# A change to a kernel

A Trainium2 kernel in Tile. Each change is traced through the code before it is run; then its result is given, and at the end why.

## The inputs

From the reference program:

~~~python
kernel_name = 'mk_flamingo_gated_d1_seqx_r4_651f52'
~~~

The reference program's inputs, by name, type and shape:

~~~text
x: float32 [8, 256, 512]
ctx_2048: float32 [8, 256, 512]
g_xattn: float32 [1]
g_ffn: float32 [1]
L0_xattn_encoding: float32 [2, 1, 1, 512, 16]
L0_xattn_Wq: float32 [256, 256]
L0_xattn_bq: float32 [256]
L0_xattn_Wk: float32 [256, 256]
L0_xattn_bk: float32 [256]
L0_xattn_Wv: float32 [256, 256]
L0_xattn_bv: float32 [256]
L0_xattn_Wm: float32 [256, 256]
L0_xattn_bm: float32 [256]
L0_ffn_gate_w: float32 [512, 8]
L0_ffn_w0: float32 [8, 512, 1024]
L0_ffn_w1: float32 [8, 512, 1024]
L0_ffn_wo: float32 [8, 1024, 512]
L0_ffn_decoder_segment_ids: int32 [4, 512]
L0_ffn_decoder_positions: int32 [4, 512]
~~~

## The kernel

This version passes the check below. Parts that the changes do not touch are left out, as marked.

~~~python
from contextlib import ExitStack
import concourse.bass as bass
import concourse.tile as tile
from concourse import mybir
from concourse.masks import make_identity
from concourse._compat import with_exitstack
FP = mybir.dt.float32
AF = mybir.ActivationFunctionType
ALU = mybir.AluOpType
AX = mybir.AxisListType
PSUM = bass.MemoryType.PSUM
P = 128
B, C, N = 8, 256, 512
H, HD = 16, 16
HG = P // HD
NG = H // HG
SLOT = 32
NS = P // SLOT
CC = C // P
NCH = N // P
UNITS = 2 * NG
E, M = 8, 1024
DC = N // P
MC = M // P
NT = B * CC
TOK = B * C
EPS = 1e-5
CAP = 544
HALF = CAP // 2
CT = CAP // P
AHEAD, EARLY, LATE = 6, 432, 160
CAPS = [EARLY + LATE] + [CAP] * (E - 1)
ROWS = -(-max(c + -(-(TOK - c) // P) * P for c in CAPS) // P) * P
ROW = N + 1 + E
NOBODY = 1 << 20
I32 = mybir.dt.int32
SGN, MASK, BQ, BQ2, BK, BK2, BM, GATES, REV, NCOLS = 0, 1, 9, 11, 13, 15, 17, 19, 21, 29
NOVER = -(-(TOK - CAP) // P)
@with_exitstack
def gated_cross_attention_moe(
# ... lines 41 to 52 left out
    cols: bass.AP,
    gate_w: bass.AP,
    w0: bass.AP,
    w1: bass.AP,
    wo: bass.AP,
    out: bass.AP,
):
    nc = tc.nc
    const = ctx.enter_context(tc.tile_pool(name="const", bufs=1))
    keep = ctx.enter_context(tc.tile_pool(name="keep", bufs=1))
    xres = {}
    taken = keep.tile([P, E], FP, tag="taken", name="taken")
    all_tiles = [P, E, NOVER]
    there = keep.tile(all_tiles, FP, tag="there", name="there")
    lefts = keep.tile(all_tiles, FP, tag="lefts", name="lefts")
    n_over = keep.tile([P, 1], FP, tag="n_over", name="n_over")
    n_over_i = keep.tile([P, 1], I32, tag="n_over_i", name="n_over_i")
    ident = const.tile([P, P], FP, tag="ident", name="ident")
    make_identity(nc, ident)
    neg_half = const.tile([P, CC], FP, tag="neg_half", name="neg_half")
    nc.gpsimd.memset(neg_half, -0.5)
    col = const.tile([P, NCOLS], FP, tag="col", name="col")
    tg = const.tile([P, 2], FP, tag="tg", name="tg")
    tbm = const.tile([P, CC], FP, tag="tbm", name="tbm")
    gw = const.tile([P, DC, E], FP, tag="gw", name="gw")
    rev_w = col[:, REV : REV + E].unsqueeze(1).to_broadcast([P, CC, E])
    def steps(name, n, first, step, down=0):
        whole = const.tile([P, n], I32, tag=f"{name}_i", name=f"{name}_i")
        nc.gpsimd.iota(whole, [[step, n]], base=first, channel_multiplier=down)
        t = const.tile([P, n], FP, tag=name, name=name)
        nc.gpsimd.tensor_copy(t, whole)
        return t, whole
    base = steps("base", E, 0, ROWS)[0]
    over = const.tile([P, E, NOVER], FP, tag="over", name="over")
    step = steps("step", NOVER, 0, P)[0]
    for e in range(E):
        nc.gpsimd.tensor_scalar(over[:, e, :], step, float(e * ROWS + CAPS[e]), None, ALU.add)
    ahead = steps("ahead", E * NOVER, E * NOVER, -1)[0]
    experts = steps("experts", E, 0, 1)[0]
    row = steps("row", 1, 0, 0, 1)[0]
    number = steps("number", NT, 0, P, 1)[1]
    before = const.tile([P, P], FP, tag="before", name="before")
    nc.gpsimd.memset(before, 1.0)
    nc.gpsimd.affine_select(before, before, [[1, P]], ALU.is_gt, 0.0, base=0, channel_multiplier=-1)
    ones = const.tile([P, P], FP, tag="ones", name="ones")
    nc.gpsimd.memset(ones, 1.0)
    nc.gpsimd.tensor_copy(taken, base)
    spare = const.tile([P, 2, NS], FP, tag="spare", name="spare")
    nc.gpsimd.memset(spare, 0.0)
    for par in range(2):
        nc.gpsimd.affine_select(
            spare[:, par, :],
            spare[:, par, :],
            [[-SLOT, NS]],
            ALU.not_equal,
            1.0,
            base=-HD * (1 - par),
            channel_multiplier=1,
        )
    spare_col = const.tile([P, 2], FP, tag="spare_col", name="spare_col")
    nc.vector.tensor_reduce(spare_col, spare, AX.X, ALU.add)
    half_col = const.tile([P, 2], FP, tag="half_col", name="half_col")
    dram = ctx.enter_context(tc.tile_pool(name="dram", bufs=1, space=bass.MemoryType.DRAM))
    rows = dram.tile([E * ROWS, ROW], FP, tag="rows", name="rows")
    out_rows = out.rearrange("b c n -> (b c) n")
    class Norm:
        def __init__(self, pool, part, srcs):
            self.srcs = srcs
            self.mv = pool.tile([P, CC, 2], FP, tag="mv" + part, name="mv")
            self.st = [pool.tile([P, 6], FP, tag=f"st{part}{c}", name="st") for c in range(CC)]
            self.rstd = pool.tile([P, CC], FP, tag="rstd" + part, name="rstd")
            self.less = pool.tile([P, CC], FP, tag="less" + part, name="less")
            self.bias = pool.tile([P, CC], FP, tag="bias" + part, name="bias")
        def stats(self, c):
            nc.vector.bn_stats(self.st[c], self.srcs[c])
            nc.vector.bn_aggr(self.mv[:, c, :], self.st[c])
        def scales(self):
            nc.gpsimd.tensor_scalar(self.rstd, self.mv[:, :, 1], EPS, None, ALU.add)
            nc.gpsimd.tensor_tensor(self.rstd, self.rstd, neg_half, ALU.pow)
            nc.gpsimd.tensor_scalar(self.less, self.mv[:, :, 0], -1.0, None, ALU.mult)
            nc.gpsimd.tensor_tensor(self.bias, self.less, self.rstd, ALU.mult)
        def apply(self, eng, dst, c):
            less, rstd, bias = (t[:, c : c + 1] for t in (self.less, self.rstd, self.bias))
            if eng is nc.scalar:
                eng.activation(dst, self.srcs[c], AF.Identity, bias=bias, scale=rstd)
            else:
                eng.tensor_scalar(dst, self.srcs[c], less, rstd, ALU.add, ALU.mult)
    w_even = ctx.enter_context(tc.tile_pool(name="w_even", bufs=1))
    def load_matrix(pool, name, src, e):
        t = pool.tile([P, src.shape[1], src.shape[3]], FP, tag=name, name=name)
        nc.sync.dma_start(out=t, in_=src[bass.ds(e, 1)].rearrange("o c p m -> p (o c) m"))
        return t
    w0 = w0.rearrange("e (c p) m -> e c p m", p=P)
# ... lines 146 to 149 left out
    def matrices(e, pool):
        return tuple(load_matrix(pool, *m, e) for m in (("w0", w0), ("w1", w1), ("wo", wo)))
    def wait_for(ins, others, reason):
        for other in others:
            tc.add_manual_dep(
                ins,
                other.name,
                mybir.DependencyInfo(mybir.DependencyClass.Sync, mybir.DependencyReason.DATA),
                reason=reason,
            )
    def tiles_of(n_rows):
        return [(j, min(P, n_rows - j * P)) for j in range(-(-n_rows // P))]
    sent, groups = [], [0]
    class Rows:
        def __init__(self, pool, at, n_rows):
            self.n_rows, self.turned = n_rows, 0
            self.tiles = tiles_of(n_rows)
            self.xt = pool.tile([P, len(self.tiles), ROW], FP, tag="xt", name="xt")
            self.hT = pool.tile([P, DC, n_rows], FP, tag="hT", name="hT")
            for j, n in self.tiles:
                load = nc.sync.dma_start(
                    out=self.xt[:n, j, :], in_=rows[bass.ds(at + j * P, n), :]
                )
                wait_for(load.ins, scatters, "rows of every token")
            self.ids = [self.xt[:n, j, N : N + 1].bitcast(I32) for j, n in self.tiles]
        def turn(self, get, copy):
            if self.turned == len(self.tiles):
                return
            j, n = self.tiles[self.turned]
            self.turned += 1
            pt = get()
            for d in range(DC):
                nc.tensor.transpose(
                    pt[:, d * P : d * P + n], self.xt[:n, j, d * P : (d + 1) * P], ident[:n, :n]
# ... lines 184 to 187 left out
            )
        def turn_all(self, get, copy):
            while self.turned < len(self.tiles):
                self.turn(get, copy)
        def weights(self, e):
            return self.xt[:, :, N + 1 + e : N + 2 + e]
        def residuals(self, ys):
            self.ys = ys
            for y, at in zip(ys, self.ids):
                gather = nc.gpsimd.indirect_dma_start(
                    out=y[: at.shape[0], :],
                    out_offset=None,
                    in_=out_rows,
                    in_offset=bass.IndirectOffsetOnAxis(ap=at, axis=0),
                    bounds_check=TOK - 1,
                    oob_is_err=False,
                )
                wait_for(gather.ins, sent, "sums of the experts so far")
        def hidden(self, wg, wu, pool, sg_pool, blocks, get, later):
            self.act = pool.tile([P, MC, self.n_rows], FP, tag="act", name="act")
# ... lines 208 to 223 left out
        def gate(self, sg_pool, gu, mc, lo, step):
            sg = sg_pool.tile([P, step], FP, tag="sg", name="sg")
            nc.scalar.activation(sg, gu[0][:, :step], AF.Silu)
            nc.vector.tensor_tensor(
                self.act[:, mc, lo : lo + step], sg, gu[1][:, :step], ALU.mult
            )
        def project(self, wout, wt, get):
# ... lines 231 to 233 left out
            for j, n in self.tiles[-1:] + self.tiles[:-1]:
# ... lines 235 to 237 left out
                for mc in range(MC):
# ... lines 239 to 246 left out
                    if mc < MC - 1:
                        yield
                for i in range(parts):
                    part = y[:n, i * w : (i + 1) * w]
                    nc.vector.scalar_tensor_tensor(
# ... lines 252 to 257 left out
                    )
                scatter = nc.gpsimd.indirect_dma_start(
                    out=out_rows,
                    out_offset=bass.IndirectOffsetOnAxis(ap=self.ids[j], axis=0),
# ... lines 262 to 270 left out
    def at_once(fn, *args):
        fn(*args)
    with ExitStack() as fill:
        att, prep, ps_att = ExitStack(), ExitStack(), ExitStack()
        xp = att.enter_context(tc.tile_pool(name="att_x", bufs=3))
        wp = att.enter_context(tc.tile_pool(name="att_w", bufs=1))
        p1 = att.enter_context(tc.tile_pool(name="att_1", bufs=1))
        p2 = att.enter_context(tc.tile_pool(name="att_2", bufs=2))
        p4 = att.enter_context(tc.tile_pool(name="att_4", bufs=4))
        r1 = prep.enter_context(tc.tile_pool(name="prep_1", bufs=1, side="right"))
        r2 = prep.enter_context(tc.tile_pool(name="prep_2", bufs=2, side="right"))
        r4 = prep.enter_context(tc.tile_pool(name="prep_4", bufs=4, side="right"))
        ps_s = fill.enter_context(tc.tile_pool(name="ps_s", bufs=3, space=PSUM, side="right"))
        ps_1 = ps_att.enter_context(tc.tile_pool(name="ps_1", bufs=1, space=PSUM))
        nobody = wp.tile([P, ROW], FP, tag="nobody", name="nobody")
        nc.gpsimd.memset(nobody, 0.0)
        nc.gpsimd.memset(nobody[:, N : N + 1].bitcast(I32), NOBODY)
        vones = [
            wp.tile([P, NCH, H, 2 * HD], FP, tag=f"vones{i}", name=f"vones{i}") for i in range(2)
        ]
        for t in vones:
            nc.gpsimd.memset(t[:, :, :, HD:], 1.0)
        nms = [wp.tile([P, NCH, P], FP, tag=f"nm{par}", name=f"nm{par}") for par in range(2)]
        for t in nms:
            nc.gpsimd.memset(t, 0.0)
        def clear(e):
            at, rest = e * ROWS, CAPS[e] - CT * P
            nc.sync.dma_start(
                out=rows[at : at + CT * P, :].rearrange("(r p) c -> p r c", p=P),
                in_=nobody.unsqueeze(1).to_broadcast([P, CT, ROW]),
            )
            nc.sync.dma_start(out=rows[at + CT * P : at + CAPS[e], :], in_=nobody[:rest, :])
        def load_x(b):
            for c in range(CC):
                t = xp.tile([P, N], FP, tag=f"x{c}", name=f"x{b}_{c}")
                nc.sync.dma_start(out=t, in_=x[b, c * P : (c + 1) * P, :])
                xres[b * CC + c] = t
        def load_ctx(b):
            t = r2.tile([P, CC, N], FP, tag="ctx", name=f"ctx{b}")
            nc.sync.dma_start(out=t, in_=kv[b].rearrange("(c p) n -> p c n", p=P))
            return t
        def weight(name, src, shape, pool=r1):
            t = pool.tile(shape, FP, tag=name, name=name)
            nc.sync.dma_start(out=t, in_=src)
            return t
        def square(name, src, pool=r1):
            return weight(name, src.rearrange("(c p) o -> p c o", p=P), [P, CC, C], pool)
        ctxs = {}
        ctxs[0] = load_ctx(0)
        wk_s = square("wk", wk)
        load_x(0)
        nc.sync.dma_start(out=col, in_=cols)
        wq_s = square("wq", wq)
        f = weight("f", enc.rearrange("f p n -> p f n"), [P, 2, N])
        wv_s = square("wv", wv)
        bv_s = weight("bv", bv.rearrange("(g p) -> p g", p=P), [P, CC])
        wm_s = square("wm", wm, wp)
        nc.sync.dma_start(out=gw, in_=gate_w.rearrange("(c p) e -> p c e", p=P))
        nc.scalar.activation(tg, col[:, GATES : GATES + 2], AF.Tanh)
        nc.vector.tensor_scalar(f[:, 1, :], f[:, 1, :], col[:, SGN : SGN + 1], None, ALU.mult)
        for par in range(2):
            nc.vector.tensor_reduce(
                half_col[:, par : par + 1], col[:, MASK + par : MASK + HG : 2], AX.X, ALU.add
            )
        nc.vector.tensor_scalar(half_col, half_col, float(HD**0.5), None, ALU.mult)
        whole = slice(0, N)
        halves = slice(0, N // 2), slice(N // 2, N)
        banks = []
        def bank():
            if not banks:
                banks.append(ps_1.tile([P, N], FP, tag="m", name="m"))
            return banks[0]
        def run(todo):
            products = [t for t in todo if t[0] in matmuls]
            banks.clear()
            later = [fn(*args) for fn, args in sorted(products, key=lambda t: t[0] is not attend)]
            for fn in later:
                if fn:
                    fn()
            for fn, args in todo:
                if fn not in matmuls:
                    fn(*args)
        def full(fn, *args):
            run([(fn, (*args, h)) for h in range(2)])
        def alone(fn, *args):
            run([(fn, args)])
        def constant_bias():
            ps = bank()
            for c in range(CC):
                for g in range(NG):
                    nc.tensor.matmul(
                        ps[:, c : c + 1],
                        lhsT=wm_s[:, g, c * P : (c + 1) * P],
# ... lines 364 to 366 left out
                    )
            def later():
                nc.vector.tensor_tensor(tbm, ps[:, :CC], col[:, BM : BM + CC], ALU.add)
                nc.vector.tensor_scalar(tbm, tbm, tg[:, 0:1], None, ALU.mult)
            return later
        xns, straight, turned, qs, ks, keys = {}, {}, {}, {}, {}, {}
        qas, es, avs_, outs, ats, pays, logit = {}, {}, {}, {}, {}, {}, {}
        norms = {}
        def query_stats(b, c):
            if c == 0:
                norms[b] = Norm(p2, "q", [xres[b * CC + c2] for c2 in range(CC)])
            norms[b].stats(c)
        def query_norm(b):
            xns[b] = r1.tile([P, CC, N], FP, tag="xn", name=f"xn{b}")
            norms[b].scales()
            for c in range(CC):
                norms[b].apply(nc.gpsimd if b else nc.scalar, xns[b][:, c, :], c)
        def loads(b):
            load_x(b)
            ctxs[b] = load_ctx(b)
        def turn(b, name, g, cols):
            src, w, bias = (xns[b], wq_s, BQ) if name == "q" else (ctxs[b], wk_s, BK)
            ps = bank()[:, : cols.stop - cols.start]
            for c in range(CC):
                nc.tensor.matmul(
                    ps,
                    lhsT=w[:, c, g * P : (g + 1) * P],
# ... lines 394 to 397 left out
            def later():
                if cols.start == 0:
                    straight[b, name, g] = r4.tile([P, N], FP, tag="straight", name="straight")
                t = straight[b, name, g]
                nc.scalar.activation(
                    t[:, cols], ps, AF.Identity, bias=col[:, bias + g : bias + g + 1]
                )
                if cols.stop == N:
                    swapped = r4.tile([P, N], FP, tag="swapped", name="swapped")
                    for i in range(2):
                        nc.sync.dma_start(out=swapped[i::2, :], in_=t[1 - i :: 2, :])
                    turned[b, name, g] = swapped
            return later
        def rotate(b, name, g):
            eng = nc.vector if (b, name, g) == (0, "k", 0) else nc.gpsimd
            t, swapped = straight.pop((b, name, g)), turned.pop((b, name, g))
            a = r1.tile([P, N], FP, tag=f"a{name}", name="a")
            eng.tensor_tensor(a, t, f[:, 0, :], ALU.mult)
            eng.tensor_tensor(swapped, swapped, f[:, 1, :], ALU.mult)
            if name == "q":
                qs[b, g] = p1.tile([P, N], FP, tag=f"q{g}", name="q")
# ... lines 419 to 421 left out
            for par in range(2):
                t = p1.tile([P, N], FP, tag=f"k{g}{par}", name="k")
# ... lines 424 to 431 left out
                ks[UNITS * b + 2 * g + par] = t
        def values(b, mc, cols):
            ps = bank()[:, cols]
            for c in range(CC):
# ... lines 436 to 444 left out
            )
        def slot(j):
            return slice(j * SLOT, (j + 1) * SLOT)
        def spare_of(u):
            return HD * (1 - u % 2)
        def scores(u, i, jp):
            q, k = qs[u // UNITS, u // 2 % 2], ks[u]
            nm = nms[u % 2]
            ps = ps_s.tile([P, 2, N], FP, tag="s", name="s")
# ... lines 454 to 466 left out
        def turn_half(src, h, at=None):
            ps = bank()[:, halves[h if at is None else at]]
            for i in range(2):
                nc.tensor.transpose(ps[:, i * P : (i + 1) * P], src(2 * h + i), ident)
            return ps
        def lower(u, h):
            ps = turn_half(lambda i: nms[u % 2][:, i, :], h, 1)
            def later():
                if h == 0:
                    qas[u] = p2.tile([P, N], FP, tag="qa", name="qa")
                cols = halves[h]
                nc.vector.tensor_tensor(
                    qas[u][:, cols], ps, qs[u // UNITS, u // 2 % 2][:, cols], ALU.add
                )
            return later
        def exponentials(u, mc, jp):
            if (u, mc) not in es:
                es[u, mc] = p4.tile([P, NS, N], FP, tag="e", name="e")
            ps = ps_s.tile([P, 2, N], FP, tag="s", name="s")
            for j in range(2):
                sl = slot(2 * jp + j)
                nc.tensor.matmul(
# ... lines 489 to 491 left out
                    start=True,
                    stop=True,
                )
            nc.scalar.activation(
                es[u, mc][:, 2 * jp : 2 * jp + 2, :], ps, AF.Exp, scale=float(HD**-0.5)
            )
        def attend(u, mc):
            b, g, par = u // UNITS, u // 2 % 2, u % 2
            if mc == 0:
                avs_[u] = ps_1.tile([P, N], FP, tag="av", name="av")
            e = es.pop((u, mc))
            for j in range(NS):
                nc.tensor.matmul(
                    avs_[u][slot(j), :],
                    lhsT=vones[b % 2][:, mc, g * HG + 2 * j + par, :],
                    rhs=e[:, j, :],
# ... lines 508 to 512 left out
            def later():
                t = p1.tile([P, N], FP, tag="avs", name="avs")
                nc.scalar.copy(t, avs_[u])
                avs_[u] = t
            return later
        def normalise(u, h):
            b, g, par = u // UNITS, u // 2 % 2, u % 2
            ps = turn_half(lambda i: avs_[u][:, i * P : (i + 1) * P], h)
            def later():
                by = ps.rearrange("p (i j d) -> p i j d", i=NCH // 2, d=SLOT)
                rec = p2.tile([P, NCH // 2, NS], FP, tag="rec", name="rec")
                nc.vector.reciprocal(rec, by[:, :, :, HD])
                if par == 0 and h == 0:
                    outs[b, g] = p2.tile([P, NCH, NS, 2, HD], FP, tag="o", name="o")
                nc.vector.tensor_tensor(
                    outs[b, g][:, 2 * h : 2 * h + 2, :, par, :],
                    by[:, :, :, :HD],
                    rec.unsqueeze(3).to_broadcast([P, NCH // 2, NS, HD]),
                    ALU.mult,
                )
            return later
        def turn_back(b, g, h, other=False):
            ps = turn_half(
                lambda i: outs[b, g][:, i].rearrange("p j q d -> p (j q d)"), h, h ^ other
            )
            def later():
                if h == 0:
                    ats[b, g] = p1.tile([P, N], FP, tag=f"at{g}", name="at")
                nc.scalar.copy(ats[b, g][:, halves[h]], ps)
            return later
        merged = {}
        def merge(b, c, cols):
            x_t = xres[b * CC + c]
            ps = bank()[:, : cols.stop - cols.start]
            for g in range(NG):
                nc.tensor.matmul(
                    ps,
                    lhsT=wm_s[:, g, c * P : (c + 1) * P],
# ... lines 551 to 554 left out
            def later():
                if cols.start == 0:
                    merged[c] = p2.tile([P, N], FP, tag="mrg", name="mrg")
                t = merged[c]
                nc.scalar.activation(
                    t[:, cols], ps, AF.Identity, bias=tbm[:, c : c + 1], scale=tg[:, 0:1]
                )
                if cols.stop == N:
                    (nc.vector if b == B - 1 else nc.gpsimd).tensor_tensor(x_t, x_t, t, ALU.add)
                    nc.sync.dma_start(out=out[b, c * P : (c + 1) * P, :], in_=x_t)
            return later
        def token_stats(b, c):
            if c == 0:
                norms[b] = Norm(p2, "t", [xres.pop(b * CC + c2) for c2 in range(CC)])
            norms[b].stats(c)
            if c == CC - 1:
                norms[b].scales()
        def token_norm(b, c):
            if c == 0:
                pays[b] = p2.tile([P, CC, ROW], FP, tag="pay", name="pay")
            norms[b].apply(nc.scalar, pays[b][:, c, :N], c)
        hTs = {}
        def token_turn(b, c, h):
            ps = turn_half(lambda d: pays[b][:, c, d * P : (d + 1) * P], h)
            def later():
                if h == 0:
                    hTs[c] = p2.tile([P, DC, P], FP, tag="hT", name="hT")
                nc.scalar.copy(
                    hTs[c][:, 2 * h : 2 * h + 2, :], ps.rearrange("p (d t) -> p d t", d=DC // 2)
                )
            return later
        def small(name, shape, dtype=FP):
            return p2.tile(shape, dtype, tag=name, name=name)
        def wide(a):
            return a.unsqueeze(2).to_broadcast([P, CC, E])
        routes = {}
        def choose(b, c, at):
            lg = bank()[:, halves[at]][:, :E]
            hT = hTs.pop(c)
            for d in range(DC):
                nc.tensor.matmul(
                    lg,
                    lhsT=hT[:, d, :],
                    rhs=gw[:, d, :],
                    start=(d == 0),
                    stop=(d == DC - 1),
                )
            def later():
                if c == 0:
                    routes[b] = {"vals": small("logits", [P, CC, E])}
                nc.vector.tensor_copy(routes[b]["vals"][:, c, :], lg)
            return later
        def largest(b, k):
            r = routes[b]
            if k:
                rest = small("rest", [P, CC, E])
                nc.vector.scalar_tensor_tensor(
                    rest, r["hot0"], -3.0e38, r["vals"], ALU.mult, ALU.add
                )
                r["vals"] = rest
            m = small(f"m{k}", [P, CC])
            nc.vector.tensor_reduce(m, r["vals"], AX.X, ALU.max)
            eq = small(f"eq{k}", [P, CC, E])
            nc.vector.tensor_tensor(eq, r["vals"], wide(m), ALU.is_equal)
            r[f"m{k}"], r["eq"] = m, eq
        def first_of(b, k):
            r = routes[b]
            eq = r.pop("eq")
            nc.vector.tensor_tensor(eq, eq, rev_w, ALU.mult)
            at = small(f"at{k}", [P, CC])
            nc.vector.tensor_reduce(at, eq, AX.X, ALU.max)
            hot = small(f"hot{k}", [P, CC, E])
            nc.vector.tensor_tensor(hot, rev_w, wide(at), ALU.is_equal)
            r[f"hot{k}"] = hot
        def compare(b):
            r = routes[b]
            t = small("r", [P, CC])
            nc.vector.tensor_tensor(t, r["m1"], r["m0"], ALU.subtract)
            nc.scalar.activation(t, t, AF.Exp)
            both = small("both", [P, CC, E])
            nc.vector.tensor_tensor(both, r["hot0"], r["hot1"], ALU.add)
            r["r"], r["both"] = t, both
        def count(b):
            r = routes[b]
            cnt = bank()[:, halves[1]]
            for i, lhs in enumerate((before, ones)):
                nc.tensor.matmul(
                    cnt[:, i * CC * E : (i + 1) * CC * E],
                    lhsT=lhs,
                    rhs=r["both"].rearrange("p c e -> p (c e)"),
                    start=True,
                    stop=True,
                )
            def later():
                counts = small("counts", [P, 2 * CC, E])
                nc.vector.tensor_copy(
                    counts, cnt[:, : 2 * CC * E].rearrange("p (c e) -> p c e", e=E)
                )
                at = r["place"] = small("place", [P, CC, E])
                for c in range(CC):
                    nc.vector.tensor_tensor(at[:, c, :], counts[:, c, :], taken, ALU.add)
                    nc.vector.tensor_tensor(taken, counts[:, CC + c, :], taken, ALU.add)
            return later
        def shares(b):
            r = routes[b]
            t = r["r"]
            den = small("den", [P, CC])
            nc.vector.tensor_scalar(den, t, 1.0, None, ALU.add)
            nc.vector.reciprocal(den, den)
            nc.vector.tensor_scalar(den, den, tg[:, 1:2], None, ALU.mult)
            nc.vector.tensor_tensor(t, t, den, ALU.mult)
            r["den"] = den
        def weigh(b):
            r = routes[b]
            pay = r["pay"] = pays.pop(b)
            wts = small("wts", [P, CC, E])
            nc.vector.tensor_tensor(wts, r["hot0"], wide(r["den"]), ALU.mult)
            wts2 = small("wts2", [P, CC, E])
            nc.vector.tensor_tensor(wts2, r["hot1"], wide(r["r"]), ALU.mult)
            nc.vector.tensor_tensor(pay[:, :, N + 1 : ROW], wts, wts2, ALU.add)
            nc.gpsimd.tensor_copy(
                pay[:, :, N].bitcast(I32), number[:, b * CC : (b + 1) * CC]
            )
        def send(b, k):
            r = routes[b]
            hot, pay = r[f"hot{k}"], r["pay"]
            nc.vector.tensor_tensor(hot, hot, r["place"], ALU.mult)
            at = small(f"at_{k}", [P, CC])
            nc.vector.tensor_reduce(at, hot, AX.X, ALU.add)
            at_i = small(f"at_i{k}", [P, CC], I32)
            nc.vector.tensor_copy(at_i, at)
            for c in range(CC):
                ins = nc.gpsimd.indirect_dma_start(
                    out=rows,
                    out_offset=bass.IndirectOffsetOnAxis(ap=at_i[:, c : c + 1], axis=0),
                    in_=pay[:, c, :],
                    in_offset=None,
                    bounds_check=E * ROWS - 1,
                    oob_is_err=False,
                ).ins
                tc.declare_no_dep(ins, group="scatters", reason="rows differ")
                tc.add_to_no_dep_group("scatters", ins)
                scatters.append(ins)
        router = (
            (largest, 0), (first_of, 0), (largest, 1), (first_of, 1), (compare,),
            (count,), (shares,), (weigh,), (send, 0), (send, 1),
        )
        matmuls = (
            attend, turn, values, merge, lower, normalise, turn_back, token_turn, choose, count,
            constant_bias,
        )
        beside = {}
        def do(step, place, fn, *args):
            beside.setdefault((step, place), []).append((fn, args))
        per_batch = UNITS * NCH
        LAG = NCH + 1
        group_turns = ("k", 0), ("q", 0), ("k", 1), ("q", 1)
        for b in range(B):
            t = b * per_batch
            if b:
                do(t - 17, 1, loads, b)
                for c in range(CC):
                    do(t - 15, 1 + c, query_stats, b, c)
                do(t - 15, 2, query_norm, b)
                first = (-12, -10, -3, -1) if b == 1 else (-14, -12, -3, -1)
                for i, name_g in zip(first, group_turns):
                    for h, cols in enumerate(halves):
                        do(t + i + h, 2, turn, b, *name_g, cols)
                for i, name_g in zip((-4, -3, 4, 5), group_turns):
                    do(t + i, 2, rotate, b, *name_g)
            at = (2, 2, 3, 4) if b == 0 else (-8, -7, -6, 1) if b == 1 else (-10, -9, -8, 1)
            for mc, i in enumerate(at):
                if b:
                    do(t + i, 2, values, b, mc, halves[0])
                else:
                    do(i, 1 if mc == 3 else 2, values, b, mc, halves[mc == 1])
            for w in range(UNITS):
                u = UNITS * b + w
                s = t + w * NCH
                for mc in range(NCH):
                    do(s + LAG + 1 + mc, 1, attend, u, mc)
                for h in range(2):
                    do(s + NCH - 1 + h, 2 - h, lower, u, h)
                    if u + 1 < UNITS * B:
                        do(s + LAG + 5, 1 + h, normalise, u, h)
                        if w % 2:
                            last = h and (b, w) == (B - 2, UNITS - 1)
                            do(s + LAG + 6 + h - last, 1 + h, turn_back, b, w // 2, h, last)
            if b + 1 == B:
                break
            s = t + per_batch + LAG + 3
            if b + 2 == B:
                for c in range(CC):
                    do(s + c, 2, merge, b, c, whole)
                    do(s + 2, 1 + c, token_stats, b, c)
                    do(s + 3, 2, token_norm, b, c)
                    do(s + 4 + c, 2, full, token_turn, b, c)
                    do(s + 6, 1 + c, choose, b, c, 1 - c)
                at = "7.1 7.1 7.2 7.2 8.1 9.1 9.1 9.2 9.2 10.1"
            else:
                for c in range(CC):
                    for h, cols in enumerate(halves):
                        do(s + 1 + 2 * c + h, 2, merge, b, c, cols)
                        do(s + 9 + 2 * c + (c and h), 1 + h, token_turn, b, c, h)
                    do(s + 5, 1 + c, token_stats, b, c)
                    do(s + 7, 1 + c, token_norm, b, c)
                    do(s + 13, 1 + c, choose, b, c, c)
                at = "14.1 14.2 15.1 15.2 16.2 17.1 17.2 18.1 18.2 19.1"
                if b + 1 == AHEAD:
                    at = at[:-9] + "19.2 20.1"
            for i, (fn, *args) in zip(at.split(), router):
                do(s + int(i[:-2]), int(i[-1]), fn, b, *args)
        do(-5, 2, turn, 0, "k", 0, whole)
        for c in range(CC):
            do(-5, 2, query_stats, 0, c)
        do(-5, 2, query_norm, 0)
        do(-4, 2, turn, 0, "q", 0, whole)
        do(-3, 0, rotate, 0, "k", 0)
        do(-3, 0, rotate, 0, "q", 0)
        do(0, 2, turn, 0, "k", 1, whole)
        do(1, 2, turn, 0, "q", 1, whole)
        do(3, 2, rotate, 0, "k", 1)
        do(3, 2, rotate, 0, "q", 1)
        do(11, 2, constant_bias)
        for e in range(E):
            do(2 * e, 0, clear, e)
# ... lines 781 to 784 left out
        def start_early():
            prep.close()
            pool = fill.enter_context(tc.tile_pool(name="early", bufs=1, side="right"))
            early["pool"] = pool
            early["sg"] = fill.enter_context(tc.tile_pool(name="early_sg", bufs=2, side="right"))
            nc.vector.tensor_scalar(taken[:, 0:1], taken[:, 0:1], float(EARLY), None, ALU.max)
            early["rows"] = Rows(pool, 0, EARLY)
            early["y"] = [
                pool.tile([P, N], FP, tag=f"y{j}", name="y") for j, _ in early["rows"].tiles
            ]
        do(t + 4, 2, start_early)
        def turn_early():
            banks.clear()
            early["rows"].turn(bank, nc.scalar.copy)
        for at in ((t + 9, 1), (t + 9, 2), (t + 11, 1), (t + 11, 2)):
            do(*at, turn_early)
        held = []
        holding = [True]
        def later(fn, *args):
            held.append((fn, args))
            if not holding[0]:
                flush()
        def flush():
            while held:
                fn, args = held.pop(0)
                fn(*args)
        def pair():
            ps = ps_s.tile([P, 2, N], FP, tag="s", name="s")
            return ps[:, 0, :], ps[:, 1, :]
        def early_work():
            wg, wu, wout = firsts[0]
            r = early["rows"]
            yield from r.hidden(wg, wu, early["pool"], early["sg"], 1, pair, later)
            yield from r.project(wout, r.weights(0), lambda: pair()[0])
        def go(n):
            for _ in range(n):
                next(work, None)
        with tc.manual_schedule():
            for t in range(min(k[0] for k in beside), max(k[0] for k in beside) + 1):
                for place in range(3):
                    run(beside.pop((t, place), ()))
                    if place == 2:
                        continue
# ... lines 828 to 837 left out
            work = early_work()
            go(1)
            full(normalise, UNITS * B - 1)
            go(2)
            full(turn_back, b, NG - 1)
            go(1)
            alone(merge, b, 0, whole)
            go(1)
            alone(merge, b, 1, whole)
            for c in range(CC):
                token_stats(b, c)
            for c in range(CC):
                token_norm(b, c)
            go(7)
            full(token_turn, b, 0)
            go(1)
            full(token_turn, b, 1)
            go(1)
            run([(choose, (b, c, c)) for c in range(CC)])
            for fn, *args in router:
                if fn is count:
                    go(4)
                run([(fn, (b, *args))])
            holding[0] = False
            flush()
            att.close()
            ps_att.close()
            w_odd = ctx.enter_context(tc.tile_pool(name="w_odd", bufs=1, reuse_waits="tile"))
            nc.vector.tensor_tensor(
                lefts, taken.unsqueeze(2).to_broadcast(all_tiles), over, ALU.subtract
            )
            nc.vector.tensor_scalar(there, lefts, 0.0, None, ALU.is_gt)
            nc.vector.tensor_reduce(n_over, there, AX.XY, ALU.add)
            nc.vector.tensor_copy(n_over_i, n_over)
            go(14)
        loop_stack = ExitStack()
        loop_p = loop_stack.enter_context(tc.tile_pool(name="loop", bufs=1))
        ps_x = ctx.enter_context(tc.tile_pool(name="ps_x", bufs=2, space=PSUM))
        def get_x():
            return ps_x.tile([P, N], FP, tag="pt", name="pt")
        n_over_v = nc.values_load(n_over_i[0:1, 0:1], min_val=0, max_val=E * NOVER)
        with tc.For_i(0, n_over_v, 1):
            rank = loop_p.tile(all_tiles, FP, tag="rank", name="rank")
            nc.vector.tensor_tensor(rank, there, ahead.rearrange("p (e k) -> p e k", e=E), ALU.mult)
            best = loop_p.tile([P, 1], FP, tag="best", name="best")
            nc.vector.tensor_reduce(best, rank, AX.XY, ALU.max)
            nc.vector.tensor_scalar(rank, rank, best, None, ALU.is_equal)
            nc.vector.tensor_tensor(there, there, rank, ALU.subtract)
            def pick(name, values):
                picked = loop_p.tile(all_tiles, FP, tag="picked", name="picked")
                nc.vector.tensor_tensor(picked, rank, values, ALU.mult)
                t = loop_p.tile([P, 1], FP, tag=name, name=name)
                nc.vector.tensor_reduce(t, picked, AX.XY, ALU.add)
                return t
            n_left = pick("n_left", lefts)
            where = loop_p.tile([P, 2], I32, tag="where", name="where")
            nc.vector.tensor_copy(
                where[:, 0:1], pick("which", experts.unsqueeze(2).to_broadcast(all_tiles))
            )
            nc.vector.tensor_copy(where[:, 1:2], pick("start", over))
            e_v = nc.values_load(where[0:1, 0:1], min_val=0, max_val=E - 1)
            at_v = nc.values_load(where[0:1, 1:2], min_val=CAP, max_val=E * ROWS - P)
            hot = loop_p.tile([P, E], FP, tag="hot", name="hot")
            nc.vector.tensor_reduce(hot, rank, AX.X, ALU.add)
# ... lines 902 to 904 left out
            wt = loop_p.tile([P, 1, 1], FP, tag="wt", name="wt")
            nc.vector.tensor_tensor(hot, hot, r.xt[:, 0, N + 1 :], ALU.mult)
            nc.vector.tensor_reduce(wt, hot.unsqueeze(1), AX.X, ALU.add)
            valid = loop_p.tile([P, 1], FP, tag="valid", name="valid")
            nc.vector.tensor_tensor(valid, row, n_left, ALU.is_lt)
            number_f = loop_p.tile([P, 1], FP, tag="number_f", name="number_f")
            nc.vector.tensor_copy(number_f, r.ids[0])
# ... lines 912 to 916 left out
            r.ids = [loop_p.tile([P, 1], I32, tag="number_i", name="number_i")]
            nc.vector.tensor_copy(r.ids[0], number_f)
            y = loop_p.tile([P, N], FP, tag="y", name="y")
# ... lines 920 to 927 left out
        late_p = ctx.enter_context(tc.tile_pool(name="late", bufs=1, reuse_waits="tile"))
        fx = ctx.enter_context(tc.tile_pool(name="fx", bufs=2, reuse_waits="tile"))
        with tc.manual_schedule():
# ... lines 931 to 934 left out
            late = Rows(late_p, EARLY, LATE)
            following = Rows(fx, ROWS, CAP)
            for _ in work:
                pass
            late.turn_all(get_x, nc.vector.tensor_copy)
    actp = ctx.enter_context(tc.tile_pool(name="act", bufs=1))
    sgp = ctx.enter_context(tc.tile_pool(name="sg", bufs=3))
    yp = ctx.enter_context(tc.tile_pool(name="y", bufs=1))
    y_all = [yp.tile([P, N], FP, tag=f"y{i}", name=f"y{i}") for i in range(2 * (CT + 1))]
    for y in y_all:
        tc.keep_in_program_order(nc.vector.memset(y, 0.0))
    ps_gu = ctx.enter_context(tc.tile_pool(name="ps_gu", bufs=2, space=PSUM, side="right"))
    ps_o = ctx.enter_context(tc.tile_pool(name="ps_o", bufs=2, space=PSUM, side="right"))
    def some_ys(n):
        ys = [y_all.pop(0) for _ in range(n)]
        y_all.extend(ys)
        return ys
    def expert(ws_e, r, wt, blocks, after):
        wg, wu, wout = ws_e
        r.residuals(some_ys(len(r.tiles)))
        def gu():
            return [ps_gu.tile([P, N], FP, tag=name, name=name) for name in ("g", "u")]
# ... lines 957 to 959 left out
        for _ in r.project(wout, wt, lambda: ps_o.tile([P, N], FP, tag="po", name="po")):
# ... lines 961 to 972 left out
def kernel(**inputs):
# ... lines 974 to 978 left out
    def by_head(a):
        a = np.swapaxes(a.reshape(*a.shape[:-1], HD, H), -1, -2)
        return a.reshape(*a.shape[:-2], C), a[..., pair].reshape(*a.shape[:-2], C)
# ... lines 982 to 992 left out
    for at, v in ((BQ, bq), (BQ2, bq2), (BK, bk), (BK2, bk2)):
# ... lines 994 to 998 left out
    arrays = {
# ... lines 1000 to 1007 left out
        "enc": np.tile(enc, (1, HG, 1)),
# ... lines 1009 to 1017 left out
    for name, a in arrays.items():
        a = np.ascontiguousarray(a)
        sent[f"in_{name}"] = a
        args.append(
            nc.dram_tensor(
# ... lines 1023 to 1025 left out
    args.append(nc.dram_tensor("out_x", (B, C, N), FP, kind="ExternalOutput").ap())
# ... lines 1027 to 1031 left out
~~~

## The check

Each version is built for the chip and then run in the instruction-level simulator with its race detector on. The run must end, and the outputs must be finite and agree with the reference within bounds. A version can fail by a data race, a semaphore race, a deadlock, NaN or inf, wrong values, a read of memory that it has not written, or a refusal by the build. The simulator fills memory that was never written with NaN and refuses most reads of bytes that still belong to an earlier tile. Tile gives a tile its slot at its first write; tiles of one tag take their slots in the order in which the code first writes them, while other ready work may be reordered; a deadlock over slots is found when the kernel is built.

## Change 1, to the kernel above

~~~diff
--- before.py
+++ after.py
@@ -74,23 +74,39 @@
     col = const.tile([P, NCOLS], FP, tag="col", name="col")
     tg = const.tile([P, 2], FP, tag="tg", name="tg")
     tbm = const.tile([P, CC], FP, tag="tbm", name="tbm")
-    gw = const.tile([P, DC, E], FP, tag="gw", name="gw")
+    gw = const.tile([P, DC, SLOT], FP, tag="gw", name="gw")
+    nc.gpsimd.memset(gw, 0.0)
+    total = const.tile([P, E], FP, tag="total", name="total")
+    nc.gpsimd.memset(total, 0.0)
+    for i in range(NS):
+        nc.gpsimd.affine_select(
+            total,
+            total,
+            [[-1, E]],
+            ALU.not_equal,
+            1.0,
+            base=-i * SLOT,
+            channel_multiplier=1,
+        )
     rev_w = col[:, REV : REV + E].unsqueeze(1).to_broadcast([P, CC, E])
     def steps(name, n, first, step, down=0):
-        whole = const.tile([P, n], I32, tag=f"{name}_i", name=f"{name}_i")
+        tag, size = ("number", n) if name == "number" else ("whole", E * NOVER)
+        whole = const.tile([P, size], I32, tag=tag, name=f"{name}_i")[:, :n]
         nc.gpsimd.iota(whole, [[step, n]], base=first, channel_multiplier=down)
+        if name == "number":
+            return whole
         t = const.tile([P, n], FP, tag=name, name=name)
         nc.gpsimd.tensor_copy(t, whole)
-        return t, whole
-    base = steps("base", E, 0, ROWS)[0]
+        return t
+    base = steps("base", E, 0, ROWS)
     over = const.tile([P, E, NOVER], FP, tag="over", name="over")
-    step = steps("step", NOVER, 0, P)[0]
+    step = steps("step", NOVER, 0, P)
     for e in range(E):
         nc.gpsimd.tensor_scalar(over[:, e, :], step, float(e * ROWS + CAPS[e]), None, ALU.add)
-    ahead = steps("ahead", E * NOVER, E * NOVER, -1)[0]
-    experts = steps("experts", E, 0, 1)[0]
-    row = steps("row", 1, 0, 0, 1)[0]
-    number = steps("number", NT, 0, P, 1)[1]
+    ahead = steps("ahead", E * NOVER, E * NOVER, -1)
+    experts = steps("experts", E, 0, 1)
+    row = steps("row", 1, 0, 0, 1)
+    number = steps("number", NT, 0, P, 1)
     before = const.tile([P, P], FP, tag="before", name="before")
     nc.gpsimd.memset(before, 1.0)
     nc.gpsimd.affine_select(before, before, [[1, P]], ALU.is_gt, 0.0, base=0, channel_multiplier=-1)
@@ -325,7 +341,7 @@
         wv_s = square("wv", wv)
         bv_s = weight("bv", bv.rearrange("(g p) -> p g", p=P), [P, CC])
         wm_s = square("wm", wm, wp)
-        nc.sync.dma_start(out=gw, in_=gate_w.rearrange("(c p) e -> p c e", p=P))
+        nc.sync.dma_start(out=gw[:, :, :E], in_=gate_w.rearrange("(c p) e -> p c e", p=P))
         nc.scalar.activation(tg, col[:, GATES : GATES + 2], AF.Tanh)
         nc.vector.tensor_scalar(f[:, 1, :], f[:, 1, :], col[:, SGN : SGN + 1], None, ALU.mult)
         for par in range(2):
@@ -577,10 +593,11 @@
         def token_turn(b, c, h):
             ps = turn_half(lambda d: pays[b][:, c, d * P : (d + 1) * P], h)
             def later():
-                if h == 0:
-                    hTs[c] = p2.tile([P, DC, P], FP, tag="hT", name="hT")
+                if (c, h) == (0, 0):
+                    hTs[b] = p1.tile([P, DC, CC * P], FP, tag="hT", name="hT")
                 nc.scalar.copy(
-                    hTs[c][:, 2 * h : 2 * h + 2, :], ps.rearrange("p (d t) -> p d t", d=DC // 2)
+                    hTs[b][:, 2 * h : 2 * h + 2, c * P : (c + 1) * P],
+                    ps.rearrange("p (d t) -> p d t", d=DC // 2),
                 )
             return later
         def small(name, shape, dtype=FP):
@@ -588,21 +605,33 @@
         def wide(a):
             return a.unsqueeze(2).to_broadcast([P, CC, E])
         routes = {}
-        def choose(b, c, at):
-            lg = bank()[:, halves[at]][:, :E]
-            hT = hTs.pop(c)
+        def consider(b, at=0):
+            ps = bank()[:, halves[at]]
+            hT = hTs.pop(b)
             for d in range(DC):
                 nc.tensor.matmul(
-                    lg,
-                    lhsT=hT[:, d, :],
-                    rhs=gw[:, d, :],
-                    start=(d == 0),
-                    stop=(d == DC - 1),
+                    ps[slot(d), :], lhsT=gw[:, d, :], rhs=hT[:, d, :], start=True, stop=True
                 )
             def later():
-                if c == 0:
-                    routes[b] = {"vals": small("logits", [P, CC, E])}
-                nc.vector.tensor_copy(routes[b]["vals"][:, c, :], lg)
+                t = parts[b] = p2.tile([P, N], FP, tag="mrg", name="parts")
+                nc.scalar.copy(t[:, : CC * P], ps)
+            return later
+        parts = {}
+        def choose(b, at=1):
+            lg = bank()[:, halves[at]][:, : CC * E]
+            t = parts.pop(b)
+            for c in range(CC):
+                nc.tensor.matmul(
+                    lg[:, c * E : (c + 1) * E],
+                    lhsT=t[:, c * P : (c + 1) * P],
+                    rhs=total,
+                    start=True,
+                    stop=True,
+                )
+            def later():
+                t = small("logits", [P, CC, E])
+                routes[b] = {"vals": t}
+                nc.vector.tensor_copy(t, lg.rearrange("p (c e) -> p c e", e=E))
             return later
         def largest(b, k):
             r = routes[b]
@@ -700,8 +729,8 @@
             (count,), (shares,), (weigh,), (send, 0), (send, 1),
         )
         matmuls = (
-            attend, turn, values, merge, lower, normalise, turn_back, token_turn, choose, count,
-            constant_bias,
+            attend, turn, values, merge, lower, normalise, turn_back, token_turn, consider,
+            choose, count, constant_bias,
         )
         beside = {}
         def do(step, place, fn, *args):
@@ -749,7 +778,8 @@
                     do(s + 2, 1 + c, token_stats, b, c)
                     do(s + 3, 2, token_norm, b, c)
                     do(s + 4 + c, 2, full, token_turn, b, c)
-                    do(s + 6, 1 + c, choose, b, c, 1 - c)
+                do(s + 6, 1, consider, b, 1)
+                do(s + 6, 2, choose, b, 0)
                 at = "7.1 7.1 7.2 7.2 8.1 9.1 9.1 9.2 9.2 10.1"
             else:
                 for c in range(CC):
@@ -758,7 +788,8 @@
                         do(s + 9 + 2 * c + (c and h), 1 + h, token_turn, b, c, h)
                     do(s + 5, 1 + c, token_stats, b, c)
                     do(s + 7, 1 + c, token_norm, b, c)
-                    do(s + 13, 1 + c, choose, b, c, c)
+                do(s + 13, 1, consider, b)
+                do(s + 13, 2, choose, b)
                 at = "14.1 14.2 15.1 15.2 16.2 17.1 17.2 18.1 18.2 19.1"
                 if b + 1 == AHEAD:
                     at = at[:-9] + "19.2 20.1"
@@ -853,7 +884,9 @@
             go(1)
             full(token_turn, b, 1)
             go(1)
-            run([(choose, (b, c, c)) for c in range(CC)])
+            alone(consider, b)
+            go(1)
+            alone(choose, b)
             for fn, *args in router:
                 if fn is count:
                     go(4)
~~~

### Trace

1. The hunks in order.
   - Constants: `gw` grows to [128, 4, 32] with a GpSimd memset; new `total` [128, 8], one memset and four `affine_select`.
   - `steps`: five integer tiles share tag `whole` [128, 96], `number` keeps its own, and the return is a single value.
   - The load of `gw` goes to `gw[:, :, :E]`.
   - `token_turn`: one tile `hT` [128, 4, 256] per batch, in `p1` (1 buffer), key b.
   - New `consider` (four matmuls into quadrants, ACT copy to a tile of tag `mrg`); `choose` becomes two matmuls against `total`.
   - `matmuls` gains `consider`.
   - Schedule: s+6 for b=6, s+13 for the others, and the tail for b=7 with one more `go(1)`.

2. The algebra. `affine_select` evaluates p - e - 32i and fills 1.0 where it is 0. Trip i=0 sets (e, e); i=1 sets (32+e, e) and keeps the earlier ones; i=3 sets (96+e, e), at most row 103. `consider` puts gw[:, d, :].T @ hT[:, d, :] at rows 32d..32d+31. `choose` contracts 128 rows with `total`, so logit(token, e) is the sum over d of row 32d+e. This is the old four-step accumulation over `DC`.

3. Could unwritten bytes enter? Rows 8..31 of each slot come from gate columns 8..31, zeroed by `nc.gpsimd.memset(gw, 0.0)`; the DMA overwrites columns 0..7 only, and overlapping writes of one tile are ordered by Tile. The four matmuls write 128 partitions × 256 columns, the copy reads exactly those, and `choose` reads t columns 0..127 and 128..255. The unwritten upper half of the `mrg` tile is never read.

4. Legality. Each `consider` matmul has K=128, M=32, N=256, fp32, with outputs at partitions 0, 32, 64, 96 of one bank. Are concurrent writes to one bank a collision? All four span every row, so only the column tile differs; the Trainium skill's PSUM page allows different column tiles in one bank. `start=True` clears bits of the bank in that quadrant, not data, and no accumulation group is left open between products.

5. Shared integer tile. `base`, `step`, `ahead`, `experts`, `row` each write `whole` with iota, then `tensor_copy` reads it out. Only `t` is returned, so the tile is dead before the next iota of the one-buffer tag. `number` is read much later by `weigh`; does it share? No, `tag, size = ("number", n)` separates it, and n=16 covers `b * CC : (b + 1) * CC` up to 16.

6. The tile `hT`. For usual b, `token_turn` runs at s+9 places 1 and 2 (c=0), s+11 place 1 and s+12 place 2 (c=1). The tile is made at (0, 0), and all four quarters are written before s+13. For b=6, `full` runs at s+4 and s+5 place 2, before s+6. With one buffer: b=5 has s=104, so `consider` at 117; b=6 has s=120, first write at 124. Usual batches: s+13 against s+25. Every consumer is issued before the next first write, so no slot cycle arises.

7. Tag `mrg`, 2 buffers. Order of first writes: merged 0, merged 1, parts, then the next batch. Parts of b=5 are read at 117 place 2; b=6 merges start at 120. Merged 0's last reader, the `tensor_tensor` into x_t, is issued long before parts takes its slot. `parts.pop(b)` in `choose` runs in a later `run` than the `later` that sets it, in all three schedules.

8. Halves of the bank: `consider` now takes 256 columns where 8 were taken.
   - b=6, step 126: batch 7, w=1, has `normalise` at 116+10=126, h=0 at place 1 in columns 0..255 and h=1 at place 2 in 256..511. `consider(b, 1)` takes 256..511 at place 1, `choose(b, 0)` takes 0..15 at place 2. Disjoint.
   - Usual b: t+37, residue 5 of 16. `lower` has residues 3, 7, 11, 15 and 0, 4, 8, 12; `normalise` 2, 6, 10, 14; `turn_back` 15, 0, 7, 8; `values` 6, 7, 8, 1. At place 1 nothing else is in the bank. At place 2 stands `turn` (t'-11), which starts at column 0 for 256 columns; `choose` uses 256..271. Disjoint.
   - Tail: `alone` for each, nothing else in the bank.

9. The added `go(1)`. Gates stay in `held` until `flush()`, while `pair()` has 3 buffers. Steps of `work` before the flush go from 1+2+1+1+7+1+1+4 = 18 to 19. Would the 19th open a fourth pair whose slot waits for a held gate? The loop of `hidden` is left out. At one matmul per step a pair lasts 8 steps (4 contractions × 2 matrices), so three pairs last 24; at four steps per pair 18 would already have needed a fifth pair. Two or four per pair is excluded by the passing version; eight leaves room. An exact six cannot be ruled out from the print, though nothing in DC=4 and two matrices gives it.

10. Space, in bytes, left side during attention, padded to 32.
   - Weights 49152 (three 16 KiB matrices, shapes inferred from E, M, N); keep 864; const after the change 3776.
   - att_x 12288; att_w 2112+16384+4096+2048 = 24640; att_1 4096+8192+2048+4096+4096 = 22528.
   - att_2: qa, o, mrg 12288, pay 8384, norms 768, rec 64, small 2176 = 23680; att_4 32768. Sum 169696.
   - Right, prep: xn 4096, ctx 8192, three squares 6144, f 4096, bv 32, straight 8192, swapped 8192, a 4096 = 43040.
   - Total 212736 against about 212,800: about 100 left. The growth is 384+32-160 = 256; `hT` is neutral (2×2048 against 4096). Tight, and tags in left-out lines are not visible, but the printed sum fits.

11. Names. `parts` in `project` is used as a count; its definition falls in left-out lines, and no outer `parts` was printed before, so it should be a local of that method. Keys of `routes` are set before `largest`. No caller still indexes the result of `steps`.

12. Values. The second product multiplies fp32 partial sums by 1.0 or 0.0, so only the rounding of the logits moves. A flip of a top-two choice would need nearly equal logits, which the old order risked too.

13. Weighing. No certain fault appears. The riskiest new access is the 256-column write of `consider` beside `normalise` at step 126, closed by `do(s + 6, 1, consider, b, 1)`. The remaining doubts are the about 100 free bytes and the unseen step size of `hidden` at the 19th step; a refusal or a slot deadlock would come from there. The forecast is a pass.

Verdict before the run: it passes the check (chance of passing: 86 in 100).

### Result

The version passed the check. It also gave the right result on a Trainium2 chip.

## Why change 1 passed

A near version produced NaN or inf:

~~~text
NonfiniteError: rows_142 has 60436 nan elements, 90.625%
~~~

From that version to this one:

~~~diff
--- before.py
+++ after.py
@@ -606,6 +606,6 @@
             return a.unsqueeze(2).to_broadcast([P, CC, E])
         routes = {}
-        def consider(b):
-            ps = bank()[:, halves[0]]
+        def consider(b, at=0):
+            ps = bank()[:, halves[at]]
             hT = hTs.pop(b)
             for d in range(DC):
@@ -618,6 +618,6 @@
             return later
         parts = {}
-        def choose(b):
-            lg = bank()[:, halves[1]][:, : CC * E]
+        def choose(b, at=1):
+            lg = bank()[:, halves[at]][:, : CC * E]
             t = parts.pop(b)
             for c in range(CC):
@@ -779,6 +779,6 @@
                     do(s + 3, 2, token_norm, b, c)
                     do(s + 4 + c, 2, full, token_turn, b, c)
-                do(s + 6, 1, consider, b)
-                do(s + 6, 2, choose, b)
+                do(s + 6, 1, consider, b, 1)
+                do(s + 6, 2, choose, b, 0)
                 at = "7.1 7.1 7.2 7.2 8.1 9.1 9.1 9.2 9.2 10.1"
             else:
~~~

The riskiest place is step 126. Batch 6 has s=120, so its gate products fall at s+6, and batch 7's unit with w=1 runs `normalise` there: h=0 at place 1 in columns 0..255, h=1 at place 2 in columns 256..511. `run` issues every product before any `later` reads the shared bank, so the products of one place need disjoint columns. This rule comes from the code. `do(s + 6, 1, consider, b, 1)` and `do(s + 6, 2, choose, b, 0)` take the opposite halves.

The near version put `consider` in `halves[0]` and `choose` in `halves[1]`, the very halves that `normalise` takes. Batch 6's entries are listed first, so the transposes overwrote both results before they were copied, and the logits became attention values: finite, but wrong.

The message fits what would follow. 60436 elements at 90.625% make 66688 = 128 × 521, a tile of `rows` with 116 rows of NaN and 12 written. Likely the false routing pushed an expert past its `CAPS` entry, and the overflow loop read 128 rows that `clear` does not fill. That loop's call of `Rows` stands in left-out lines, and the message does not name the load.

The trace in hindsight. The forecast was right. Step 8 decided it: it placed both products against `normalise` at step 126 and found the halves disjoint. One step is false in part. Step 10 says "The growth is 384+32-160 = 256"; the old `steps` also made an FP tile for `number`, 64 bytes, which the change drops, so the growth is 384+32-160-64 = 192. Its total of 212736 recounts correctly for the printed tiles. Step 9 rested on the left-out loop of `hidden`, and step 10 on the shapes of the three matrices and on left-out lines; the pass settles that the 19th `go` step causes no slot deadlock and that the space suffices.

To carry over. When a product in a bank shared by several products is widened or moved to another step, list every product of that step and place with its column range, because all of them are issued before any result is copied out.
